# A change to a kernel

A Trainium2 kernel in raw Bass. Each change is traced through the code before it is run; then its result is given, and at the end why.

## The inputs

From the reference program:

~~~python
kernel_name = 'mk_perceiver_d2_seqx_r4_e1a62c'
~~~

The reference program's inputs, by name, type and shape:

~~~text
x: float32 [32, 32, 512]
ctx_512: float32 [32, 257, 128]
L0_xattn_Wq: float32 [2048, 512]
L0_xattn_w_kc_q: float32 [16, 128, 384]
L0_xattn_w_kc_kv: float32 [16, 128, 128]
L0_xattn_W_qr: float32 [16, 384, 64]
L0_xattn_W_kr: float32 [16, 128, 64]
L0_xattn_Wo: float32 [512, 2048]
L0_attn_Wq: float32 [512, 512]
L0_attn_bq: float32 [512]
L0_attn_Wk: float32 [512, 64]
L0_attn_bk: float32 [64]
L0_attn_Wv: float32 [512, 64]
L0_attn_bv: float32 [64]
L0_attn_Wo: float32 [512, 512]
L0_attn_bo: float32 [512]
L0_ffn_SU_ug: float32 [512]
L0_ffn_SU_dp: float32 [2048]
L0_ffn_Wscale_ug: float32 [4096]
L0_ffn_Wscale_dp: float32 [512]
L0_ffn_W_up: float32 [2048, 512]
L0_ffn_W_gate: float32 [2048, 512]
L0_ffn_W_down: float32 [512, 2048]
L1_xattn_Wq: float32 [2048, 512]
L1_xattn_w_kc_q: float32 [16, 128, 384]
L1_xattn_w_kc_kv: float32 [16, 128, 128]
L1_xattn_W_qr: float32 [16, 384, 64]
L1_xattn_W_kr: float32 [16, 128, 64]
L1_xattn_Wo: float32 [512, 2048]
L1_attn_w_qkv: float32 [512, 1536]
L1_attn_w_out: float32 [512, 512]
L1_attn_q_gamma: float32 [32]
L1_attn_k_gamma: float32 [32]
L1_ffn_gate_weight: float32 [32, 512]
L1_ffn_gate_up_proj: float32 [32, 384, 512]
L1_ffn_down_proj: float32 [32, 512, 192]
L1_ffn_layer_alpha: float32 []
~~~

## The kernel

This version passes the check below. Parts that the changes do not touch are left out, as marked.

~~~python
from contextlib import ExitStack
import numpy as np
import concourse.bass as bass
from concourse import mybir
ALU = mybir.AluOpType
ACT = mybir.ActivationFunctionType
F32 = mybir.dt.float32
F32R = mybir.dt.float32r
U32 = mybir.dt.uint32
AX_X = mybir.AxisListType.X
P = 128
BANK = 512
B, S, D = 32, 32, 512
TOK = B * S
NT = TOK // P
# ... lines 16 to 21 left out
AH, DH = 16, 32
# ... lines 23 to 43 left out
    def __init__(self, sem, base=0):
        self.sem, self.base = sem, base
# ... lines 46 to 48 left out
    def wait_ge(self, signal, n):
        value = signal.base + n
        if n > 0 and self.passed.get(id(signal.sem), 0) < value:
            self.e.wait_ge(signal.sem, value)
            self.passed[id(signal.sem)] = value
# ... lines 54 to 56 left out
    def take(self, name, total):
        if name not in self.sems:
            self.sems[name] = self.ctx.enter_context(self.nc.semaphore(f"s_{name}"))
        base = self.total.get(name, 0)
        self.total[name] = base + total
        return Signal(self.sems[name], base)
# ... lines 63 to 70 left out
class Shared:
# ... lines 72 to 75 left out
        banks = ctx.enter_context(nc.psum_tensor("banks", [P, 8, BANK], F32))
        self.psum = lambda first, n=1: banks[:, first:first + n, :].rearrange("p a n -> p (a n)")
# ... lines 78 to 86 left out
        take = self.signals.take
# ... lines 88 to 93 left out
        self.normed = take("normed", 0)
# ... lines 95 to 102 left out
    def statistics(self, dve, g):
# ... lines 104 to 108 left out
        dve.e.tensor_scalar(self.rstd[:, i:i + 1], self.moments[:, i, 1:2], 1e-5, None, ALU.add).then_inc(self.stat.sem, 1)
    def root(self, pool, g):
# ... lines 111 to 122 left out
    def normalise(self, dve, g, use):
# ... lines 124 to 126 left out
        dve.e.tensor_scalar(self.xn[use % 3][:], self.x[:, i, :], self.moments[:, i, 0:1], self.rstd[:, i:i + 1],
                            ALU.subtract, ALU.mult).then_inc(self.normed.sem, 1)
    def turn(self, pe, g, use, bank):
        pe.wait_ge(self.ident_landed, 16)
        pe.wait_ge(self.normed, g + 1)
# ... lines 132 to 137 left out
        self.sh, self.k, self.ap, self.src, self.n = sh, k, ap, src, n
# ... lines 139 to 145 left out
class Stage:
    def __init__(self, sh, number, left):
        self.sh, self.g0, self.left = sh, NT * number, left
        take = sh.signals.take
        self.rows = [sh.add_rows([(sh.turned, self.g0 + i + 1)]) for i in range(NT)]
        self.take = take
# ... lines 152 to 156 left out
    def root(self, pool, i):
# ... lines 158 to 168 left out
class LatentAttention(Stage):
# ... lines 170 to 172 left out
        self.after = None
# ... lines 174 to 180 left out
        sb, take, sh = self.sb, self.take, self.sh
# ... lines 182 to 188 left out
        self.pT = [tuple(sb(f"pT_{v}{i}", [P, LC, BANK], F32R) for v in ("hi", "lo")) for i in range(2)]
        self.kvs = [tuple(sb(f"kvs_{v}{i}", [P, LC, DC], F32R) for v in ("hi", "lo")) for i in range(2)]
# ... lines 191 to 235 left out
    def load_context(self, sp, b):
# ... lines 237 to 241 left out
        sp.e.dma_start(raw[:, LC, :], ctx[b, L - 1:L, :].to_broadcast([P, DC])).then_inc(landed.sem, 16)
    def pool_attention(self, pool):
# ... lines 244 to 246 left out
        for b in range(B + self.LAG_VALUES + BPT):
# ... lines 248 to 250 left out
            if 0 <= t < B:
                kv, (hi, lo) = self.kv[t % 5], self.kvs[t % 2]
                pool.wait_ge(self.mixed, t - 1)
                pool.e.tensor_copy(hi[:], kv[:, 0:LC, :]).then_inc(self.kv_split.sem, 1)
                pool.wait_ge(self.kv_split, 2 * t + 1)
                pool.e.tensor_tensor(lo[:], kv[:, 0:LC, :], hi[:], ALU.subtract).then_inc(self.kv_split.sem, 1)
# ... lines 257 to 261 left out
    def rotate_keys(self, pool, b):
# ... lines 263 to 268 left out
        pool.e.tensor_tensor(dst[:], raw[:], self.kcos[:], ALU.mult).then_inc(self.rope.sem, 1)
        if b:
            pool.wait_ge(self.rope, 5 * (b - 1) + 4)
        pool.e.tensor_tensor(rot[:, :, 0:hw], raw[:, :, hw:DC], self.ksin[:, :, 0:hw], ALU.mult).then_inc(self.rope.sem, 1)
        pool.e.tensor_tensor(rot[:, :, hw:DC], raw[:, :, 0:hw], self.ksin[:, :, hw:DC], ALU.mult).then_inc(self.rope.sem, 1)
        pool.wait_ge(self.rope, 5 * b + 3)
        pool.e.tensor_tensor(dst[:], dst[:], rot[:], ALU.add).then_inc(self.rope.sem, 1)
# ... lines 276 to 337 left out
    def mix(self, pe, b):
        if b == 0:
            pe.wait_ge(self.wn_set, self.FIRST - 1)
        pe.wait_ge(self.ctx_set, b)
        pe.wait_ge(self.pT_hi, 2 * b + 2)
        pe.wait_ge(self.pT_lo, 2 * b + 2)
        pe.wait_ge(self.kv_split, 2 * b + 2)
        accumulate(pe, self.c_bank, [p for c in range(LC) for p in parts(
            cut(self.kvs[b % 2], slice(None), c), cut(self.pT[b % 2], slice(None), c))]).then_inc(self.mixed.sem, 1)
# ... lines 347 to 390 left out
    def vector_attention(self, dve):
        self.queries_done(dve)
        for b in range(B + self.LAG_VALUES + BPT):
# ... lines 394 to 396 left out
            if 0 <= v < B:
                dve.wait_ge(self.mixed, v + 1)
                dve.e.tensor_scalar(self.of_batch(v), self.c_bank, self.kvT[v % 4][:, LC * P:LC * P + 1], None,
                                    ALU.add).then_inc(self.ctx_set.sem, 1)
            if 0 <= t < B:
                for c in range(LC):
                    hi, lo = cut(self.pT[t % 2], slice(None), c)
                    dve.wait_ge(self.pT_hi, 2 * t + c + 1)
                    dve.e.tensor_tensor(lo, self.t_bank[:, c * BANK:(c + 1) * BANK], hi, ALU.subtract).then_inc(self.pT_lo.sem, 1)
# ... lines 406 to 410 left out
            if o >= 0 and o % BPT == BPT - 1:
                i = o // BPT
                dve.wait_ge(self.projected, i + 1)
                dve.e.tensor_tensor(self.sh.x[:, i, :], self.sh.x[:, i, :], self.o_bank, ALU.add).then_inc(self.x_set.sem, 1)
                dve.wait_ge(self.x_set, i + 1)
                self.next_statistics(dve, i)
    def find_peak(self, dve, b):
# ... lines 418 to 425 left out
        dve.e.tensor_scalar(neg, mx, -1.0, 0.0, ALU.mult, ALU.min).then_inc(self.peak.sem, 1)
    def weigh(self, dve, b):
        dst, (sums, tail, rec) = self.prob[b % 3], (self.small[b % 4][:, n, :] for n in (2, 3, 4))
        dve.wait_ge(self.exped, 5 * b + 5)
        dve.e.tensor_tensor(sums, sums, tail, ALU.add).then_inc(self.weighed.sem, 1)
# ... lines 431 to 433 left out
        for r in range(4):
            dve.e.tensor_scalar(dst[:, r, :], dst[:, r, :], rec[:, r:r + 1], None, ALU.mult).then_inc(self.weighed.sem, 1)
class FoldedQueries(LatentAttention):
# ... lines 437 to 441 left out
            self.hT = tuple(sb(f"hT_{v}", [P, KD, TOK], F32R) for v in ("hi", "lo"))
            self.t1 = [sb(f"t1_{i}", [RR, XK]) for i in range(2)]
            self.t2 = [sb(f"t2_{i}", [P, DC]) for i in range(2)]
            self.mq = [tuple(sb(f"mq_{v}{i}", [P, KD * DC], F32R) for v in ("hi", "lo")) for i in range(2)]
# ... lines 446 to 461 left out
        use = self.small_use[n, h]
# ... lines 463 to 497 left out
        bank = self.small_bank(pe, 1, h)
# ... lines 499 to 503 left out
        bank = self.small_bank(pe, 2, h)
# ... lines 505 to 507 left out
        bank = self.small_bank(pe, 3, h)
# ... lines 509 to 543 left out
    def vector(self, dve):
# ... lines 545 to 550 left out
        for h in range(XH + 3):
# ... lines 552 to 567 left out
            if 0 <= f < XH:
                hi, lo = self.mq[f % 2]
                dve.wait_ge(self.mq_hi, f + 1)
                dve.e.tensor_tensor(lo[:], self.sh.psum(4 + self.small_use[3, f] % 2), hi[:], ALU.subtract).then_inc(self.mq_lo.sem, 1)
# ... lines 572 to 580 left out
class RotatedQueries(LatentAttention):
    def __init__(self, sh, name, number, left, arena, left_early):
# ... lines 583 to 586 left out
        with ExitStack() as part:
            sb, take = (lambda n, shape, dt=F32: self.sb(n, shape, dt, part)), self.take
            self.u = [sb(f"u{i}", [P, QC, DC]) for i in range(2)]
            self.qh = [tuple(sb(f"qh_{v}{i}", [P, BANK], F32R) for v in ("hi", "lo")) for i in range(2)]
            self.turn_part = [sb(f"turn_part{i}", [P, 2, BANK]) for i in range(2)]
            self.y = [sb(f"y{i}", [P, QC, BANK]) for i in range(3)]
            self.ws = [tuple(sb(f"ws_{v}{i}", [P, KD * XK + DCQ], F32R) for v in ("hi", "lo")) for i in range(2)]
            self.cosq, self.sinq = sb("cosq", [P, QC, P]), sb("sinq", [P, QC, P])
            self.hT = tuple(sb(f"hT_{v}", [P, KD, TOK], F32R) for v in ("hi", "lo"))
# ... lines 596 to 603 left out
        self.sin_set, self.cos_set = take("sin_set", 2 * n), take("cos_set", 2 * n)
# ... lines 605 to 627 left out
    def rows_early(self, dve, i):
        if i == 0:
            self.begin_early(dve)
            self.kcq_low(dve, 0)
            self.kcq_low(dve, 1)
        self.normalise(dve, i)
        if i:
            self.rows_lo(dve, i - 1)
# ... lines 636 to 665 left out
        accumulate(pe, self.sh.psum(self.ASK), [p for c in range(KD) for p in parts(
            cut(self.ws[h % 2], slice(None), slice(c * XK, (c + 1) * XK)), self.tokens(c, t))]).then_inc(self.asked.sem, 1)
    def fold_u(self, pe, h):
        bank = self.sh.psum(self.SMALL)
# ... lines 670 to 678 left out
    def widen(self, pe, k):
        h, t = self.units[k]
        if k >= 2:
            pe.wait_ge(self.sin_set, 2 * (k - 1))
            pe.wait_ge(self.cos_set, 2 * (k - 1))
# ... lines 684 to 771 left out
    def table(self, ap, n):
        return ap.rearrange("p c (i n) -> p c i n", i=1).to_broadcast([P, n, BANK // P, P])
    def by_tile(self, ap, n):
        return ap.rearrange("p (c i n) -> p c i n", c=n, n=P)
    def rotate(self, dve, k):
# ... lines 777 to 779 left out
        for c in range(2):
            dve.e.tensor_tensor(self.by_tile(self.turn_part[k % 2][:, 1 - c, :], 1), self.by_tile(self.wide(k, c), 1),
                                self.table(self.sinq[:, c:c + 1], 1), ALU.mult).then_inc(self.sin_set.sem, 1)
        dve.wait_ge(self.narrowed, k - 2)
        for c, m in ((0, 2), (2, 1)):
# ... lines 785 to 788 left out
            dve.e.tensor_tensor(self.by_tile(out, m), self.by_tile(self.wide(k, c, m), m),
                                self.table(self.cosq[:, c:c + m], m), ALU.mult).then_inc(self.cos_set.sem, 1)
    def query_lo(self, dve, k):
        hi, lo = self.qh[k % 2]
        dve.wait_ge(self.qh_hi, k + 1)
        dve.e.tensor_tensor(lo[:], self.sh.psum(self.ASK), hi[:], ALU.subtract).then_inc(self.qh_lo.sem, 1)
# ... lines 795 to 799 left out
    def gpsimd(self, pool):
        self.begin(pool)
        for k in range(len(self.units)):
# ... lines 803 to 805 left out
            pool.e.tensor_tensor(self.by_tile(buf[:], 1), self.by_tile(buf[:], 1), self.table(self.sinq[:, 2:3], 1),
                                 ALU.mult).then_inc(self.rest_sin.sem, 1)
            pool.wait_ge(self.sin_set, 2 * k + 2)
            pool.wait_ge(self.cos_set, 2 * k + 1)
            pool.e.tensor_tensor(y[:, 0:2], y[:, 0:2], self.turn_part[k % 2][:],
                                 ALU.add).then_inc(self.pair_set.sem, 1)
            pool.wait_ge(self.rest_sin, k + 1)
            pool.wait_ge(self.cos_set, 2 * k + 2)
            pool.e.tensor_tensor(y[:, 2], y[:, 2], buf[:], ALU.add).then_inc(self.rest_set.sem, 1)
# ... lines 815 to 822 left out
class SelfAttention(Stage):
    def __init__(self, sh, name, number, left, arena, groups, normed, left_early):
        super().__init__(sh, number, left)
        self.name, self.groups, self.normed, self.left_early = name, groups, normed, left_early
        self.tpg, self.kw, self.vw = AT // groups, groups * P, groups * P if normed else groups * DH
        kw, vw, take = self.kw, self.vw, self.take
        def sb(n, shape, dt=F32):
            return arena.enter_context(sh.nc.sbuf_tensor(f"{name}_{n}", shape, dt))
        def row_buffers(n):
            return [tuple(sb(f"hT_{v}{i}", [P, KD, P], F32R) for v in ("hi", "lo")) for i in n]
        def tables():
            self.mask = sb("mask", [P, S])
            if normed:
                self.cosg, self.sing = sb("cosg", [P, 2, DH]), sb("sing", [P, 2, DH])
                self.gam = sb("gam", [P, 4, DH])
# ... lines 838 to 842 left out
        self.w_q, self.w_k, self.w_v = (tuple(sb(f"{key}_{v}", [P, KD, n], F32R) for v in ("hi", "lo"))
                                        for key, n in (("wq", D), ("wk", kw), ("wv", vw)))
        if not normed:
            tables()
        if normed:
            self.sq, self.part_c, self.part_s = ([sb(f"{key}{w}", [P, *shape]) for w in range(2)] for key, shape in (
                ("sq", (D,)), ("part_c", (AH, DH)), ("part_s", (AH, DH))))
        self.hT += row_buffers(range(2, 3))
        self.qkv = [[sb(f"{key}{i}", [P, n]) for i in range(3)] for key, n in (("qn", D), ("kn", kw), ("vn", vw))]
        self.qTb = [sb(f"qTb{i}", [P, AT, P]) for i in range(2)]
        self.pr = [sb(f"pr{i}", [P, AH, S]) for i in range(2)]
# ... lines 854 to 856 left out
        self.tiny = sb("tiny", [P, NT, 8, AH])
        if normed:
            tables()
        self.n_tabs = 9 if normed else 5
# ... lines 861 to 865 left out
        self.tabs_set = take("tabs_set", 2 if normed else 0)
        self.qkv_made = take("qkv_made", 3 * NT)
        if normed:
            self.squared, self.copied = take("squared", 2 * NT), take("copied", 2 * NT)
# ... lines 870 to 876 stand in the diff
        self.qT_set = take("qT_set", NT)
        self.kbd_act, self.kbd_dve = take("kbd_act", 2 * NT), take("kbd_dve", 2 * NT)
        self.vbd_act, self.vbd_dve = take("vbd_act", 8 * NT), take("vbd_dve", 8 * NT)
        self.scored = take("attn_scored", NT)
# ... lines 881 to 883 left out
        self.o_turned = take("pT_hi", NT)
        self.p_turned, self.pT_set = take("p_turned", NT), take("pT_set", NT)
        self.mixed, self.o_set = take("attn_mixed", NT), take("o_set", NT)
        self.projected, self.x_added = take("attn_projected", NT), take("attn_x", NT)
# ... lines 888 to 894 stand in the diff
        self.w = [sh.add_weights(sh.d[f"{name}_{key}"], KD * n, free) for key, n, free in (
            ("wq", D, [(self.w_hi, 1), (self.w_lo, 1)]), ("wk", kw, [(self.w_hi, 2), (self.wk_lo, 1)]),
            ("wv", vw, [(self.w_hi, 3), (self.w_lo, 2)]), ("wo", D, [(self.projected, NT)]))]
        self.w_o = self.w[3].ap[:, 0:KD * D].rearrange("p (k n) -> p k n", k=KD)
# ... lines 899 to 908 left out
                self.turn_use["q", i - 2] = len(self.turn_use)
                self.turn_use["k", i - 2] = len(self.turn_use)
            if 0 <= i - 4 < NT:
                self.turn_use["p", i - 4] = len(self.turn_use)
# ... lines 913 to 922 stand in the diff
        if use:
            kind, n = self.bank7[use - 1]
            if kind == "turn":
                pe.wait_ge(self.h_hi, n + 1)
# ... lines 927 to 932 left out
        use = self.turn_use[what, i]
# ... lines 934 to 942 left out
    def mix_bank(self, what, i):
        return self.sh.psum(5 + self.mix_use[what, i] % 2)
    def mix_free(self, pe, what, i):
        use = self.mix_use[what, i]
# ... lines 947 to 951 left out
                pe.wait_ge(self.o_set, n + 1)
    def q_ready(self, eng, which, i):
        if not self.normed:
            eng.wait_ge(self.qkv_set, 3 * i + which + 1)
# ... lines 956 to 962 stand in the diff
    def turn_early(self, pe, i):
        self.begin_early(pe)
        self.turn_input(pe, i)
    def halves_hi(self, act):
# ... lines 967 to 988 left out
    def sync(self, sp):
# ... lines 990 to 994 left out
        if self.normed:
            for n, g in enumerate(("gq", "gq_roll", "gk", "gk_roll")):
                sp.e.dma_start(self.gam[:, n, :], d[g].to_broadcast([P, DH])).then_inc(self.tabs.sem, 16)
            for n in range(2):
                sp.e.dma_start(self.cosg[:, n, :], d["acos"]).then_inc(self.tabs.sem, 16)
                sp.e.dma_start(self.sing[:, n, :], d["asin"]).then_inc(self.tabs.sem, 16)
        else:
            for key, tile in self.bias.items():
                sp.e.dma_start(tile[:], d[f"{self.name}_{key}"].to_broadcast(list(tile.shape))).then_inc(self.tabs.sem, 16)
        self.w[3].load(sp)
    def tensor(self, pe):
        for i in range(NT + 2):
            if i < NT:
                self.project(pe, i)
            if 0 < i < NT - 1:
# ... lines 1010 to 1023 stand in the diff
            if 0 <= i - 5 < NT:
                self.project_out(pe, i - 5)
# ... lines 1026 to 1044 stand in the diff
        self.turn_values(pe, NT - 1)
        self.after.turn_early(pe, last + 2)
        self.after.ask_early(pe, last + 2)
        self.project_out(pe, NT - 1)
        self.after.transform_early(pe, last + 2)
# ... lines 1050 to 1052 left out
    def project(self, pe, i):
        pe.wait_ge(self.h_hi, i + 1)
        pe.wait_ge(self.h_lo, i + 1)
        for which, (w_, n) in enumerate(((self.w_q, D), (self.w_k, self.kw), (self.w_v, self.vw))):
            pe.wait_ge(self.w_hi, which + 1)
            if which == 1:
                pe.wait_ge(self.wk_lo, 1)
            else:
                pe.wait_ge(self.w_lo, which // 2 + 1)
            if i:
                if not self.normed:
                    pe.wait_ge(self.qkv_set, 3 * (i - 1) + which + 1)
                elif which == 2:
# ... lines 1066 to 1071 stand in the diff
    def spread(self, pe, i):
        for which, what, n, turned in ((0, "q", AT, self.q_turned), (1, "k", self.groups, self.k_turned)):
            bank, src = self.turn_bank(what, i), self.qkv[which][i % 3]
            self.turn_free(pe, what, i)
            self.q_ready(pe, which, i)
# ... lines 1077 to 1080 left out
        bank, qt, kb = self.mix_bank("scores", i), self.qTb[i % 2], self.kbd[i % 2]
# ... lines 1082 to 1090 left out
    def turn_weights(self, pe, i):
        bank, src = self.turn_bank("p", i), self.pr[i % 2]
        self.turn_free(pe, "p", i)
        pe.wait_ge(self.exped, i + 1)
        for t in range(AT):
            ins = pe.e.transpose(bank[:, t * P:(t + 1) * P], src[:, t * HPT:(t + 1) * HPT, :], self.sh.ident[:])
        ins.then_inc(self.p_turned.sem, 1)
    def mix(self, pe, i):
        bank, vb, pt = self.mix_bank("values", i), self.vbd[i % 3], self.pTb[i % 2]
        self.mix_free(pe, "values", i)
        pe.wait_ge(self.vbd_act, 8 * i + 8)
        pe.wait_ge(self.vbd_dve, 8 * i + 8)
        pe.wait_ge(self.pT_set, i + 1)
        for b in range(BPT):
            for t in range(AT):
                ins = pe.e.matmul(bank[b * S:(b + 1) * S, t * P:(t + 1) * P], pt[:, t, b * S:(b + 1) * S],
                                  vb[:, b, t // self.tpg, :], start=True, stop=True)
        ins.then_inc(self.mixed.sem, 1)
    def turn_values(self, pe, i):
        bank = self.mix_bank("values", i)
        pe.wait_ge(self.weighed, i + 1)
        for t in range(AT):
            ins = pe.e.transpose(bank[:, t * P:(t + 1) * P], self.on[:, t * P:(t + 1) * P], self.sh.ident[:])
        ins.then_inc(self.o_turned.sem, 1)
# ... lines 1115 to 1119 left out
                                         for t in range(AT)]).then_inc(self.projected.sem, 1)
    def scalar(self, act):
        self.begin(act)
        for i in range(NT + 5):
            if i < NT and self.normed:
# ... lines 1125 to 1144 stand in the diff
    def by_batch(self, ap):
        return ap.rearrange("p k (b s) -> p k b s", s=S)
    def input_hi(self, act, i):
        self.turned(act, i)
        act.wait_ge(self.qkv_made, 3 * (i - 2))
        act.e.copy(self.by_batch(self.hT[i % 3][0][:]),
                   self.sh.psum(7).rearrange("p (k s b) -> p k b s", k=KD, s=S)).then_inc(self.h_hi.sem, 1)
    def square(self, act, i):
        for w in range(2):
            act.wait_ge(self.qkv_made, 3 * i + w + 1)
# ... lines 1155 to 1157 left out
            act.wait_ge((self.q_turned, self.k_turned)[w], i - 2)
            act.e.copy(self.qkv[w][i % 3][:], self.sh.psum(w)).then_inc(self.copied.sem, 1)
        act.wait_ge(self.qkv_made, 3 * i + 3)
        act.wait_ge(self.vbd_act, 8 * (i - 2))
        act.wait_ge(self.vbd_dve, 8 * (i - 2))
        act.e.copy(self.qkv[2][i % 3][:], self.sh.psum(2)).then_inc(self.v_set.sem, 1)
    def keep_weights(self, act, i):
        act.wait_ge(self.p_turned, i + 1)
        act.wait_ge(self.mixed, i - 1)
        act.e.copy(self.pTb[i % 2][:].rearrange("p t n -> p (t n)"), self.turn_bank("p", i)).then_inc(self.pT_set.sem, 1)
    def keep_values(self, act, i):
        act.wait_ge(self.o_turned, i + 1)
        act.wait_ge(self.projected, i - 1)
        act.e.copy(self.oTb[i % 2][:].rearrange("p t (s b) -> p t b s", s=S),
                   self.mix_bank("values", i).rearrange("p (t b s) -> p t b s", t=AT, s=S)).then_inc(self.o_set.sem, 1)
    def spread_keys(self, act, i):
        act.wait_ge(self.q_turned, i + 1)
        act.wait_ge(self.scored, i - 1)
        act.e.copy(self.qTb[i % 2][:].rearrange("p t n -> p (t n)"), self.turn_bank("q", i)).then_inc(self.qT_set.sem, 1)
        act.wait_ge(self.k_turned, i + 1)
        act.wait_ge(self.cleared, 5)
        for j in range(1, HPT, 2):
            act.e.copy(*self.key_block(i, j)).then_inc(self.kbd_act.sem, 1)
# ... lines 1181 to 1186 left out
    def key_block(self, i, j):
        rows = slice(j * DH, (j + 1) * DH)
        src = self.turn_bank("k", i)[rows, 0:self.groups * P].rearrange("p (t b s) -> p t b s", t=self.groups, s=S)
        return self.kbd[i % 2][rows, :, :, j * S:(j + 1) * S], src
    def value_block(self, i, b, j):
        src = self.qkv[2][i % 3][b * S:(b + 1) * S, :].rearrange("p (t j d) -> p t j d", t=self.groups, d=DH)
        return self.vbd[i % 3][j * S:(j + 1) * S, b, :, j * DH:(j + 1) * DH], src[:, :, j if self.normed else 0, :]
    def vector(self, dve):
        self.begin(dve)
        if self.normed:
            dve.wait_ge(self.tabs, 16 * self.n_tabs)
            dve.e.tensor_tensor(self.cosg[:], self.cosg[:], self.gam[:, 0::2, :], ALU.mult).then_inc(self.tabs_set.sem, 1)
            dve.e.tensor_tensor(self.sing[:], self.sing[:], self.gam[:, 1::2, :], ALU.mult).then_inc(self.tabs_set.sem, 1)
        for i in range(NT + 2):
# ... lines 1201 to 1216 stand in the diff
            if 0 <= i - 3 < NT:
# ... lines 1218 to 1230 stand in the diff
        self.keep_mixed(dve, NT - 1)
        self.add_output(dve, NT - 2)
        self.after.rows_early(dve, last + 2)
        self.add_output(dve, NT - 1)
    def sum_weights(self, dve, i):
        dve.wait_ge(self.exped, i + 1)
        dve.e.tensor_reduce(self.tiny[:, i, 5, :], self.pr[i % 2][:], AX_X, ALU.add).then_inc(self.summed.sem, 1)
        dve.wait_ge(self.summed, 2 * i + 1)
        dve.e.reciprocal(self.tiny[:, i, 6, :], self.tiny[:, i, 5, :]).then_inc(self.summed.sem, 1)
    def add_output(self, dve, i):
        dve.wait_ge(self.projected, i + 1)
        dve.e.tensor_tensor(self.sh.x[:, i, :], self.sh.x[:, i, :], self.sh.psum(7), ALU.add).then_inc(self.x_added.sem, 1)
        dve.wait_ge(self.x_done, i + 1)
        self.next_statistics(dve, i)
    def input_lo(self, dve, i):
        hi, lo = self.hT[i % 3]
        dve.wait_ge(self.h_hi, i + 1)
        dve.e.tensor_tensor(self.by_batch(lo[:]), self.sh.psum(7).rearrange("p (k s b) -> p k b s", k=KD, s=S),
                            self.by_batch(hi[:]), ALU.subtract).then_inc(self.h_lo.sem, 1)
    def add_biases(self, dve, i):
        dve.wait_ge(self.tabs, 16 * self.n_tabs)
        for which, (key, n) in enumerate((("bq", D), ("bk", self.kw), ("bv", self.vw))):
            dve.wait_ge(self.qkv_made, 3 * i + which + 1)
            if which < 2:
                dve.wait_ge((self.q_turned, self.k_turned)[which], i - 2)
# ... lines 1256 to 1258 left out
            dve.e.tensor_tensor(self.qkv[which][i % 3][:], self.sh.psum(which)[:, 0:n], self.bias[key][:],
                                ALU.add).then_inc(self.qkv_set.sem, 1)
    def heads(self, ap):
        return ap.rearrange("p (h d) -> p h d", d=DH)
    def norm_sums(self, dve, i):
        for w in range(2):
            dve.wait_ge(self.squared, 2 * i + w + 1)
            dve.e.tensor_reduce(self.tiny[:, i, w, :], self.heads(self.sq[w][:]), AX_X, ALU.add).then_inc(self.norm_sum.sem, 1)
        dve.wait_ge(self.norm_sum, 3 * i + 2)
        sums = self.tiny[:, i, 0:2, :]
# ... lines 1269 to 1293 stand in the diff
        dve.wait_ge(self.cleared, 5)
        for j in range(0, HPT, 2):
            dve.e.tensor_copy(*self.key_block(i, j)).then_inc(self.kbd_dve.sem, 1)
        self.q_ready(dve, 2, i)
# ... lines 1298 to 1301 left out
    def of_heads(self, ap):
        return ap.rearrange("p (h o) -> p h o", o=1).to_broadcast([P, AH, S])
    def mask_scores(self, dve, i):
        dst, mx = self.pr[i % 2], self.tiny[:, i, 4, :]
# ... lines 1306 to 1308 left out
        dve.e.tensor_tensor(dst[:], self.mix_bank("scores", i).rearrange("p (h s) -> p h s", s=S),
                            self.mask[:].rearrange("p (o s) -> p o s", o=1).to_broadcast([P, AH, S]),
                            ALU.add).then_inc(self.masked.sem, 1)
        dve.wait_ge(self.masked, 2 * i + 1)
        dve.e.tensor_reduce(mx, dst[:], AX_X, ALU.max).then_inc(self.masked.sem, 1)
        if self.normed:
            dve.wait_ge(self.masked, 2 * i + 2)
            dve.e.tensor_tensor(dst[:], dst[:], self.of_heads(mx), ALU.subtract).then_inc(self.shifted.sem, 1)
    def keep_mixed(self, dve, i):
        dve.wait_ge(self.mixed, i + 1)
        dve.wait_ge(self.summed, 2 * i + 2)
        dve.wait_ge(self.o_turned, i)
        dve.e.tensor_tensor(self.heads(self.on[:]), self.heads(self.mix_bank("values", i)), self.of_heads(self.tiny[:, i, 6, :]),
                            ALU.mult).then_inc(self.weighed.sem, 1)
    def gpsimd(self, pool):
        self.begin(pool)
# ... lines 1325 to 1330 stand in the diff
            s = i - 3
            if 0 <= s < NT:
                pr = self.pr[s % 2]
                if not self.normed:
                    pool.wait_ge(self.masked, 2 * s + 2)
                    pool.e.tensor_tensor(pr[:], pr[:], self.of_heads(self.tiny[:, s, 4, :]),
                                         ALU.subtract).then_inc(self.shifted.sem, 1)
            o = i - 5
            if 0 <= o < NT:
                if not self.normed:
                    pool.wait_ge(self.x_added, o + 1)
# ... lines 1342 to 1358 stand in the diff
        self.name, self.left_early, self.left_turning = name, left_early, left_turning
        self.after = None
        take = self.take
        def sb(n, shape, dt=F32):
# ... lines 1363 to 1370 left out
        self.ug = [tuple(sb(f"ug_{v}{i}", [P, KD * P], F32R) for v in ("hi", "lo")) for i in range(3)]
        self.sg = [sb(f"sg{i}", [P, TOK]) for i in range(2)]
        self.hT = tuple(sb(f"hT_{v}", [P, KD, TOK], F32R) for v in ("hi", "lo"))
# ... lines 1374 to 1396 left out
    def butterfly_ops(self, src, dst, stride):
        n = src.shape[1]
        return [(dst[:, at + (stride if op == ALU.subtract else 0), :], src[:, at, :], src[:, at + stride, :], op)
                for at in range(n) if not at & stride for op in (ALU.add, ALU.subtract)]
# ... lines 1401 to 1412 left out
    def rows_early(self, dve, i):
        for t in self.EARLY.get(i - 1, ()):
            self.scale_rows(dve, t)
        for t in self.EARLY.get(i, ()):
            self.normalise(dve, t)
        for t in self.EARLY.get(i - 2, ()):
            self.sum_rows(dve, t)
        for t in self.EARLY.get(i - 2, ()):
            self.rows_lo(dve, t)
# ... lines 1422 to 1434 left out
    def sync(self, sp):
# ... lines 1436 to 1439 left out
        sp.e.dma_start(self.ws_down[:], d["ws_down"].to_broadcast([P, D])).then_inc(self.tabs.sem, 16)
# ... lines 1441 to 1473 left out
    def widen_and_down(self, pe):
# ... lines 1475 to 1494 left out
        for i in range(NT):
# ... lines 1496 to 1498 left out
            if i:
                self.after.turn_early(pe, i - 1)
# ... lines 1501 to 1535 left out
    def vector(self, dve):
# ... lines 1537 to 1544 left out
        dve.e.tensor_tensor(self.su[:], self.ws_up[:], self.su_dp[:], ALU.mult).then_inc(self.scaled.sem, 1)
# ... lines 1546 to 1548 left out
        for a in range(FC):
# ... lines 1550 to 1554 left out
            dve.e.scalar_tensor_tensor(out=self.z[:, a, :], in0=self.unit(2 * a + 1), scalar=self.su[:, a:a + 1],
                                       in1=self.sg[a % 2][:], op0=ALU.mult, op1=ALU.mult).then_inc(self.z_set.sem, 1)
            done = self.sum_down(dve, done, 1, self.down_dve)
        for i in range(NT):
            if i:
                self.after.rows_early(dve, i - 1)
            dve.wait_ge(self.downed, i + 1)
            dve.e.tensor_tensor(self.moved, self.sh.psum(i), self.ws_down[:], ALU.mult).then_inc(self.x_moved.sem, 1)
            dve.wait_ge(self.x_moved, 2 * i + 1)
            dve.e.tensor_tensor(self.sh.x[:, i, :], self.sh.x[:, i, :], self.moved, ALU.add).then_inc(self.x_moved.sem, 1)
            dve.wait_ge(self.x_moved, 2 * i + 2)
            self.next_statistics(dve, i)
    def scale_rows(self, dve, i):
        scale = self.su_ug[:].rearrange("p (k o) -> p k o", o=1).to_broadcast([P, KD, P])
# ... lines 1569 to 1571 left out
        dve.e.tensor_tensor(self.hs[i % 2], self.sh.psum(i % 2).rearrange("p (k n) -> p k n", k=KD), scale,
                            ALU.mult).then_inc(self.h_scaled.sem, 1)
    def sum_rows(self, dve, i):
        rows, half, e, n = self.sums[i % 2], self.half, dve.e, 4 * i
        dve.wait_ge(self.h_kept, i + 1)
        e.tensor_tensor(half[:, 0::2, :], rows[:, 0::2, :], rows[:, 1::2, :], ALU.add).then_inc(self.h_summed.sem, 1)
        e.tensor_tensor(half[:, 1::2, :], rows[:, 0::2, :], rows[:, 1::2, :], ALU.subtract).then_inc(self.h_summed.sem, 1)
        dve.wait_ge(self.h_summed, n + 2)
        e.tensor_tensor(rows[:, 0:2, :], half[:, 0:2, :], half[:, 2:4, :], ALU.add).then_inc(self.h_summed.sem, 1)
# ... lines 1581 to 1599 left out
    def gpsimd(self, pool):
# ... lines 1601 to 1608 left out
        self.after.halves_pool(pool)
        for i in range(NT):
            self.next_root(pool, i)
    def split_up_lo(self, pool, n):
        hi, lo = self.ug[n % 3]
        pool.wait_ge(self.ug_hi, n + 1)
        pool.e.tensor_tensor(lo[:], self.ug_source(n), hi[:], ALU.subtract).then_inc(self.ug_lo.sem, 1)
class Experts(Stage):
# ... lines 1617 to 1621 left out
    NW, NX, NY, AHEAD = 6, 6, 3, 5
# ... lines 1623 to 1627 left out
        take, n = self.take, self.BLOCKS
# ... lines 1629 to 1641 left out
        self.steps, self.before = sb("steps", [P, TOPK]), sb("before", [P, P])
# ... lines 1643 to 1651 left out
        self.blocks, self.first, self.last = sb("blocks", [P, 1]), sb("first", [P, 1]), sb("last", [P, 1])
# ... lines 1653 to 1692 left out
        self.both, self.stored = take("downed", NT), take("cosq_landed", 16 * NT)
# ... lines 1694 to 1707 left out
    def sync(self, sp):
        d = self.sh.d
        x_done, _ = self.left[0]
        sp.e.dma_start(self.sums[1][:, :], d["nothing"]).then_inc(self.x_kept.sem, 16)
# ... lines 1712 to 1716 left out
        sp.e.dma_start(self.alpha[:], d["alpha"].to_broadcast([P, 1])).then_inc(self.tabs.sem, 16)
# ... lines 1718 to 1754 left out
    def lay_counts(self, sp, j):
# ... lines 1756 to 1761 left out
        sp.e.dma_start(self.laid[n % self.NLIM][:], self.counts[bass.ds(e, 1), :].to_broadcast([P, TOK])).then_inc(
            self.laid_in[n % self.NLIM].sem, 16)
    def keep_normed(self, sp, i):
        sp.wait_ge(self.sh.normed, self.g0 + i + 1)
# ... lines 1766 to 1775 left out
    def rows_early(self, dve, i):
        for t in self.EARLY.get(i, ()):
            self.begin_early(dve)
            self.norm_rows(dve, t)
        if i == 10:
            dve.wait_ge(self.tabs, 16 * 10)
            dve.e.tensor_scalar(self.member[:, :, NE:P], self.tri[:, 0:NT * (P - NE)].rearrange("p (i n) -> p i n", i=NT), 0.0,
                                None, ALU.mult).then_inc(self.early_clear.sem, 1)
            dve.e.tensor_scalar(self.same[:, :, 0:1].rearrange("p i o -> p (i o)"), self.places[:, 0:NT], 0.0, None,
                                ALU.mult).then_inc(self.early_clear.sem, 1)
            dve.e.tensor_scalar(self.lane[:], self.places[:, 0:1], -0.5, None, ALU.add).then_inc(self.lane_set.sem, 1)
        if i == 11:
            self.choose(dve, 0)
        if i == 12:
            self.weigh(dve, 0)
# ... lines 1791 to 1806 left out
    def tensor(self, pe):
# ... lines 1808 to 1819 left out
        slot, last = None, None
        for j in range(self.BLOCKS + 1):
            if j < self.BLOCKS:
                last, slot = slot, pe.e.value_load(self.slot_i[0:1, j:j + 1], min_val=0, max_val=self.NW - 1)
                self.hidden(pe, j, slot)
            else:
                last = slot
# ... lines 1827 to 1834 left out
    def turn_tile(self, pe, i):
        self.begin_early(pe)
        pe.wait_ge(self.sh.normed, self.g0 + i + 1)
# ... lines 1838 to 1905 left out
        sh = self.sh
# ... lines 1907 to 1962 left out
    def vector(self, dve):
        sh = self.sh
# ... lines 1965 to 1973 left out
        for j in range(self.BLOCKS + 1):
            if j < self.BLOCKS:
# ... lines 1976 to 1978 left out
                dve.e.scalar_tensor_tensor(out=self.z[j % 2][:], in0=self.gu_bank(j)[:, EI:2 * EI], scalar=self.share[:, j:j + 1],
                                           in1=self.sg[j % 2][:], op0=ALU.mult, op1=ALU.mult).then_inc(self.z_made.sem, 1)
# ... lines 1981 to 1988 left out
        for i in range(NT):
            dve.wait_ge(self.even_back[i], 16)
            dve.e.tensor_tensor(sh.x[:, i, :], sh.x[:, i, :], self.h[:, i, :], ALU.add).then_inc(self.both.sem, 1)
# ... lines 1992 to 1994 left out
    def find_row(self, dve, j):
        found, half, spare = self.found[:, j:j + 1], self.row_f[:, j:j + 1], self.spare[:, j:j + 1]
        dve.wait_ge(self.seen, j + 1)
        dve.e.tensor_scalar(half, found, float(TOK), 0.5, ALU.add, ALU.mult).then_inc(self.row_set.sem, 1)
        dve.e.tensor_scalar(spare, found, float(TOK) - 1.0, self.lane[:, 0:1], ALU.is_ge, ALU.mult).then_inc(self.row_set.sem, 1)
        dve.wait_ge(self.row_set, 4 * j + 2)
        dve.e.tensor_tensor(half, half, spare, ALU.add).then_inc(self.row_set.sem, 1)
        dve.wait_ge(self.row_set, 4 * j + 3)
        dve.e.tensor_copy(self.row[:, j:j + 1], half).then_inc(self.row_set.sem, 1)
    def find_share(self, dve, j):
# ... lines 2005 to 2007 left out
        dve.e.tensor_tensor(self.picked[:], self.is_who[:], self.xg[j % self.NX][:, D:D + NE], ALU.mult).then_inc(self.share_set.sem, 1)
        dve.wait_ge(self.share_set, 3 * j + 2)
        dve.e.tensor_reduce(self.share[:, j:j + 1], self.picked[:], AX_X, ALU.add).then_inc(self.share_set.sem, 1)
        dve.wait_ge(self.share_set, 3 * j + 3)
    def norm_rows(self, dve, i):
        dve.wait_ge(self.sh.rstd_set, self.g0 + i + 1)
        dve.e.tensor_scalar(self.h[:, i, :], self.sh.x[:, i, :], self.sh.moments[:, i, 0:1], self.sh.rstd[:, i:i + 1],
                            ALU.subtract, ALU.mult).then_inc(self.sh.normed.sem, 1)
    def make_plan(self, dve):
# ... lines 2017 to 2034 left out
        e.scalar_tensor_tensor(out=self.limit[:], in0=self.sh.psum(5)[:, 0:self.COLS], scalar=-float(P), in1=self.places[:],
                               op0=ALU.mult, op1=ALU.add).then_inc(self.planned.sem, 1)
# ... lines 2037 to 2043 left out
        e.scalar_tensor_tensor(out=self.fresh_i[:], in0=self.limit[0:1, :], scalar=1.0, in1=self.more[:], op0=ALU.is_lt,
                               op1=ALU.mult).then_inc(self.planned.sem, 1)
# ... lines 2046 to 2100 left out
    def gpsimd(self, pool):
# ... lines 2102 to 2109 left out
        for j in range(self.BLOCKS):
# ... lines 2111 to 2114 left out
            pool.e.indirect_dma_start(self.sums[j % 2][:, :], bass.IndirectOffsetOnAxis(ap=self.row[:, j:j + 1], axis=0),
                                      self.y[j % self.NY][:], None, compute_op=ALU.add).then_inc(self.added[j % 2].sem, 16)
# ... lines 2117 to 2126 left out
        sh = Shared(nc, ctx, d)
# ... lines 2128 to 2134 left out
        first.after = stage(SelfAttention, "L0a", KVH, False, first.mixed_all)
        first.after.after = stage(HadamardFfn, "L0f", first.after.projected_all, first.after.turned_all)
        second = first.after.after.after = stage(RotatedQueries, "L1x", first.after.after.widened)
        second.after = stage(SelfAttention, "L1a", AT, True, second.mixed_all)
        second.after.after = stage(Experts, "L1f", out, second.after.projected_all)
# ... lines 2140 to 2219 left out
def layout(i):
# ... lines 2221 to 2235 left out
        both = np.concatenate([i[g + "w_kc_kv"], wo_t], 2).reshape(XH // OUT_HEADS, OUT_HEADS, P, OUT_PACK)
# ... lines 2237 to 2266 left out
    qkv = i[a + "w_qkv"]
# ... lines 2268 to 2301 left out
~~~

## The check

Each version is built for the chip and then run in the instruction-level simulator with its race detector on. The run must end, and the outputs must be finite and agree with the reference within bounds. A version can fail by a data race, a semaphore race, a deadlock, NaN or inf, wrong values, a read of memory that it has not written, or a refusal by the build. The simulator fills memory that was never written with NaN and refuses most reads of bytes that still belong to an earlier tile.

## Change 1, to the kernel above

~~~diff
--- before.py
+++ after.py
@@ -870,7 +870,7 @@
             self.v_set = take("v_set", NT)
             self.norm_sum, self.norm_root = take("norm_sum", 3 * NT), take("norm_root", NT)
             self.turned_dve, self.turned_pool = take("turned_dve", 4 * NT), take("turned_pool", 4 * NT)
-            self.qk_set = take("qk_set", 2 * NT)
+            self.cos_set = take("qk_set", 2 * NT)
         else:
             self.qkv_set = take("qkv_set", 3 * NT)
         self.q_turned, self.k_turned = take("q_turned", NT), take("k_turned", NT)
@@ -888,7 +888,7 @@
         self.x_biased = take("x_biased", 0 if normed else NT)
         self.x_done = self.x_added if normed else self.x_biased
         self.ends = [(self.x_done, NT)]
-        self.projected_all = [(self.qkv_made, 3 * NT), (self.copied, 2 * NT), (self.v_set, NT), (self.qk_set, 2 * NT)] if normed else [
+        self.projected_all = [(self.qkv_made, 3 * NT), (self.copied, 2 * NT), (self.v_set, NT), (self.turned_dve, 4 * NT)] if normed else [
             (self.qkv_made, 3 * NT), (self.qkv_set, 3 * NT)]
         self.turned_all = [(self.pT_set, NT)]
         self.after = None
@@ -913,10 +913,10 @@
         self.turn_order = list(self.turn_use)
         self.mix_use = {}
         for i in range(NT + 5):
+            if 0 <= i - 5 < NT:
+                self.mix_use["values", i - 5] = len(self.mix_use)
             if 0 <= i - 3 < NT:
                 self.mix_use["scores", i - 3] = len(self.mix_use)
-            if 0 <= i - 5 < NT:
-                self.mix_use["values", i - 5] = len(self.mix_use)
         self.mix_order = list(self.mix_use)
     def bank7_free(self, pe, what, i):
         use = self.bank7.index((what, i))
@@ -956,7 +956,7 @@
         elif which == 2:
             eng.wait_ge(self.v_set, i + 1)
         else:
-            eng.wait_ge(self.qk_set, 2 * i + which + 1)
+            eng.wait_ge(self.turned_dve, 4 * i + 2 * which + 2)
     def begin_early(self, eng):
         for signal, n in self.left_early:
             eng.wait_ge(signal, n)
@@ -1010,14 +1010,14 @@
                 self.turn_input(pe, i + 1)
             if i == 1:
                 self.begin(pe)
+            if 0 <= i - 5 < NT:
+                self.mix(pe, i - 5)
             if 0 <= i - 3 < NT:
                 self.score(pe, i - 3)
             if 0 <= i - 5 < NT:
-                self.mix(pe, i - 5)
+                self.turn_values(pe, i - 5)
             if 0 <= i - 2 < NT:
                 self.spread(pe, i - 2)
-            if 0 <= i - 5 < NT:
-                self.turn_values(pe, i - 5)
             if 0 <= i - 4 < NT:
                 self.turn_weights(pe, i - 4)
             self.after.turn_early(pe, i)
@@ -1026,19 +1026,19 @@
             self.after.ask_early(pe, i)
             self.after.transform_early(pe, i)
         last = NT + 2
+        self.mix(pe, NT - 3)
         self.score(pe, NT - 1)
-        self.mix(pe, NT - 3)
+        self.turn_values(pe, NT - 3)
         self.turn_weights(pe, NT - 2)
         self.after.turn_early(pe, last)
         self.mix(pe, NT - 2)
-        self.turn_values(pe, NT - 3)
-        self.turn_weights(pe, NT - 1)
         self.after.ask_early(pe, last)
         self.project_out(pe, NT - 3)
         self.after.transform_early(pe, last)
+        self.turn_values(pe, NT - 2)
+        self.turn_weights(pe, NT - 1)
         self.after.turn_early(pe, last + 1)
         self.mix(pe, NT - 1)
-        self.turn_values(pe, NT - 2)
         self.after.ask_early(pe, last + 1)
         self.project_out(pe, NT - 2)
         self.after.transform_early(pe, last + 1)
@@ -1066,6 +1066,7 @@
                     pe.wait_ge(self.v_set, i)
                 else:
                     pe.wait_ge(self.copied, 2 * (i - 1) + which + 1)
+                    pe.wait_ge(self.cos_set, 2 * (i - 1) + which + 1)
             accumulate(pe, self.sh.psum(which)[:, 0:n], [p for k in range(KD) for p in parts(
                 cut(self.hT[i % 3], slice(None), k, slice(None)),
                 cut(w_, slice(None), k, slice(None)))]).then_inc(self.qkv_made.sem, 1)
@@ -1125,20 +1126,16 @@
                 self.square(act, i)
             if 0 < i < NT - 1:
                 self.input_hi(act, i + 1)
+            if 0 <= i - 5 < NT:
+                self.keep_values(act, i - 5)
+            if 0 <= i - 2 < NT:
+                self.spread_keys(act, i - 2)
             if 0 <= i - 3 < NT:
                 act.wait_ge(self.shifted, i - 2)
                 pr = self.pr[(i - 3) % 2]
                 act.e.activation(pr[:], pr[:], ACT.Exp, scale=float(DH) ** -0.5).then_inc(self.exped.sem, 1)
-            if 0 <= i - 2 < NT:
-                self.spread_keys(act, i - 2)
-            if 0 <= i - 5 < NT - 3:
-                self.keep_values(act, i - 5)
-            if 0 <= i - 4 < NT - 1:
+            if 0 <= i - 4 < NT:
                 self.keep_weights(act, i - 4)
-            if i >= NT + 2:
-                self.keep_values(act, i - 5)
-            if i == NT + 2:
-                self.keep_weights(act, NT - 1)
             if 0 <= i - 2 < NT:
                 self.spread_values(act, i - 2)
             self.after.keep_early(act, i)
@@ -1201,16 +1198,19 @@
             if i < NT:
                 if self.normed:
                     self.norm_sums(dve, i)
+                    self.turn_cosines(dve, i)
                 else:
                     self.add_biases(dve, i)
             if 0 < i < NT - 1:
                 self.input_lo(dve, i + 1)
+            if 0 <= i - 5 < NT:
+                self.keep_mixed(dve, i - 5)
             if 0 <= i - 3 < NT:
                 self.mask_scores(dve, i - 3)
-            if 0 <= i - 5 < NT:
-                self.keep_mixed(dve, i - 5)
             if 0 <= i - 2 < NT:
                 self.spread_dve(dve, i - 2)
+            if i < NT and self.normed:
+                self.turn_and_norm(dve, i)
             if i + 2 < NT:
                 self.normalise(dve, i + 2)
             self.after.rows_early(dve, i)
@@ -1218,13 +1218,11 @@
                 self.sum_weights(dve, i - 3)
             if 0 <= i - 5 < NT:
                 self.add_output(dve, i - 5)
-            if i < NT and self.normed:
-                self.norm_and_turn(dve, i)
         last = NT + 2
+        self.keep_mixed(dve, NT - 3)
         self.mask_scores(dve, NT - 1)
+        self.after.rows_early(dve, last)
         self.sum_weights(dve, NT - 1)
-        self.keep_mixed(dve, NT - 3)
-        self.after.rows_early(dve, last)
         self.keep_mixed(dve, NT - 2)
         self.add_output(dve, NT - 3)
         self.after.rows_early(dve, last + 1)
@@ -1269,25 +1267,24 @@
         dve.e.tensor_scalar(sums, sums, 1.0 / DH, 1e-6, ALU.mult, ALU.add).then_inc(self.norm_sum.sem, 1)
     def across(self, ap):
         return ap.rearrange("p (o d) -> p o d", o=1).to_broadcast([P, AH, ap.shape[-1]])
-    def norm_and_turn(self, dve, i):
+    def turn_cosines(self, dve, i):
         for w in range(2):
-            q = self.heads(self.qkv[w][i % 3][:])
-            root = self.tiny[:, i, 2 + w, :].rearrange("p (h o) -> p h o", o=1).to_broadcast([P, AH, DH])
-            dve.wait_ge(self.norm_root, i + 1)
-            dve.wait_ge(self.copied, 2 * i + w + 1)
-            dve.e.tensor_tensor(q, q, root, ALU.mult).then_inc(self.turned_dve.sem, 1)
-        for w in range(2):
-            dve.wait_ge(self.turned_dve, 4 * i + w + 1)
+            dve.wait_ge(self.qkv_made, 3 * i + w + 1)
             dve.wait_ge(self.tabs_set, 2)
             if i:
-                dve.wait_ge(self.qk_set, 2 * (i - 1) + w + 1)
-            dve.e.tensor_tensor(self.part_c[w][:], self.heads(self.qkv[w][i % 3][:]), self.across(self.cosg[:, w, :]),
-                                ALU.mult).then_inc(self.turned_dve.sem, 1)
+                dve.wait_ge(self.turned_dve, 4 * (i - 1) + 2 * w + 2)
+            dve.e.tensor_tensor(self.part_c[w][:], self.heads(self.sh.psum(w)), self.across(self.cosg[:, w, :]),
+                                ALU.mult).then_inc(self.cos_set.sem, 1)
+    def turn_and_norm(self, dve, i):
         for w in range(2):
-            dve.wait_ge(self.turned_dve, 4 * i + 2 + w + 1)
+            root = self.tiny[:, i, 2 + w, :].rearrange("p (h o) -> p h o", o=1).to_broadcast([P, AH, DH])
+            dve.wait_ge(self.cos_set, 2 * i + w + 1)
             dve.wait_ge(self.turned_pool, 4 * i + 2 * w + 2)
-            dve.e.tensor_tensor(self.heads(self.qkv[w][i % 3][:]), self.part_c[w][:], self.part_s[w][:],
-                                ALU.add).then_inc(self.qk_set.sem, 1)
+            dve.e.tensor_tensor(self.part_c[w][:], self.part_c[w][:], self.part_s[w][:], ALU.add).then_inc(self.turned_dve.sem, 1)
+            dve.wait_ge(self.norm_root, i + 1)
+            dve.wait_ge(self.turned_dve, 4 * i + 2 * w + 1)
+            dve.wait_ge((self.q_turned, self.k_turned)[w], i - 2)
+            dve.e.tensor_tensor(self.heads(self.qkv[w][i % 3][:]), self.part_c[w][:], root, ALU.mult).then_inc(self.turned_dve.sem, 1)
     def spread_dve(self, dve, i):
         dve.wait_ge(self.k_turned, i + 1)
         dve.wait_ge(self.scored, i - 1)
@@ -1325,6 +1322,16 @@
         pool.e.memset(self.vbd[2][:], 0.0).then_inc(self.cleared.sem, 1)
         for i in range(NT + 5):
             if i < NT and self.normed:
+                hd = DH // 2
+                for w in range(2):
+                    q = self.heads(self.qkv[w][i % 3][:])
+                    pool.wait_ge(self.copied, 2 * i + w + 1)
+                    pool.wait_ge(self.tabs_set, 2)
+                    if i:
+                        pool.wait_ge(self.turned_dve, 4 * (i - 1) + 2 * w + 1)
+                    for lo, hi in ((0, hd), (hd, 0)):
+                        pool.e.tensor_tensor(self.part_s[w][:, :, lo:lo + hd], q[:, :, hi:hi + hd],
+                                             self.across(self.sing[:, w, lo:lo + hd]), ALU.mult).then_inc(self.turned_pool.sem, 1)
                 half = self.sh.power[:].rearrange("p (o h) -> p o h", o=1).to_broadcast([P, 2, AH])
                 pool.wait_ge(self.norm_sum, 3 * i + 3)
                 pool.e.tensor_tensor(self.tiny[:, i, 2:4, :], self.tiny[:, i, 0:2, :], half, ALU.pow).then_inc(self.norm_root.sem, 1)
@@ -1342,17 +1349,6 @@
                     pool.e.tensor_tensor(self.sh.x[:, o, :], self.sh.x[:, o, :], self.bias["bo"][:],
                                          ALU.add).then_inc(self.x_biased.sem, 1)
                 self.next_root(pool, o)
-            if i < NT and self.normed:
-                hd = DH // 2
-                for w in range(2):
-                    q = self.heads(self.qkv[w][i % 3][:])
-                    pool.wait_ge(self.turned_dve, 4 * i + w + 1)
-                    pool.wait_ge(self.tabs_set, 2)
-                    if i:
-                        pool.wait_ge(self.qk_set, 2 * (i - 1) + w + 1)
-                    for lo, hi in ((0, hd), (hd, 0)):
-                        pool.e.tensor_tensor(self.part_s[w][:, :, lo:lo + hd], q[:, :, hi:hi + hd],
-                                             self.across(self.sing[:, w, lo:lo + hd]), ALU.mult).then_inc(self.turned_pool.sem, 1)
 class HadamardFfn(Stage):
     def __init__(self, sh, name, number, left, arena, left_early, left_turning):
         super().__init__(sh, number, left)
~~~

### Trace

1. The hunks, in order.
- 870: `qk_set` renamed `cos_set`, total 2·NT.
- 888: `projected_all` ends on `turned_dve` 4·NT instead of `qk_set`.
- 913: `mix_use` order, values before scores (banks 5, 6).
- 956: `q_ready` waits on `turned_dve`.
- 1010, 1026: TensorE order of mix, score, turn_values, spread, and the tail.
- 1066: `project` also waits on `cos_set`.
- 1125: ScalarE order.
- 1201, 1218: VectorE order; `turn_cosines` early, `turn_and_norm` mid-trip.
- 1269: `turn_cosines` reads `psum(w)` (banks 0, 1) and writes `part_c`; `turn_and_norm` writes `qkv[w]`.
- 1325, 1342: GpSimd sine products move to the top of the trip and wait on `copied`.

2. Counts. NT = 1024/128 = 8. `turned_dve` per tile: add q (4i+1), multiply q (4i+2), add k (4i+3), multiply k (4i+4). `q_ready` waits 4i+2 and 4i+4, the two multiplies that write `qkv`. Total 32 = 4·NT. `cos_set` gets 2 per tile, 16 in all. The arithmetic: scaling by `root` per head commutes with the rotation, so (c+s)·root equals the old value up to rounding.

3. Does VectorE's new read of banks 0 and 1 collide with ScalarE? The Trainium skill, "PSUM — Partial Sum Buffer", states that two engines on one bank and quadrant at once collide, reads against reads included. ScalarE in `square(act, i)` per w: the square (lines 1155–1157, left out), then `act.e.copy(self.qkv[w][i % 3][:], self.sh.psum(w)).then_inc(self.copied.sem, 1)`. `turn_cosines` waits only for `qkv_made`, `tabs_set` and `turned_dve`; it has no wait on `copied`.
- It follows `norm_sums(i)`, which waits `squared` 2i+1 and 2i+2.
- w=0: if the left-out lines increment `squared` before the copy of that w, the ScalarE order is sq0, copy0, sq1, copy1. `squared` 2i+2 comes from sq1, later in ScalarE's strict FIFO than copy0, so bank 0 is at best covered through queue order.
- w=1: copy1 is issued after sq1. VectorE, after `squared` 2i+2, runs one reduce, a small `tensor_scalar`, cosine w=0, then cosine w=1 on `psum(1)`. At i=0: waits `qkv_made` 2, `tabs_set` 2; `copied` 2 is never awaited by VectorE. Copy1 also waits `k_turned` i−2, which from i=3 can delay it. No semaphore orders ScalarE's read of bank 1 against VectorE's read of bank 1.
- The old code read only SBUF here, after `dve.wait_ge(self.copied, 2 * i + w + 1)`; that wait went out with the block.
Finding: an unordered ScalarE-read and VectorE-read of bank 1, on every tile of stage L1a, with both reads falling close in time.

4. TensorE overwriting banks 0, 1. `project(i)` waits `copied` and `cos_set` 2(i−1)+which+1; at i=1, which=1 that is 2, the cosine k read of tile 0. Closed by the added line. The next stage waits `turned_dve` 32, whose adds waited `cos_set` 15 and 16.

5. `qkv[w]` write by `turn_and_norm` against ScalarE's copy and GpSimd's reads. The add waits `turned_pool` 4i+2w+2, and GpSimd waited `copied` 2i+w+1; the multiply waits for the add. Both are ordered. `part_s` rewrite at i waits `turned_dve` 4(i−1)+2w+1, the add that read it. `part_c` rewrite waits 4(i−1)+2w+2, the multiply that read it. GpSimd touches SBUF only, which is legal.

6. Bank assignment under the new `mix_use`. Order: s0 (0), s1 (1), v0 (2), s2 (3), v1 (4), s3 (5), … v5 (12), s7 (13)? Recount: v_n = 2+2n while paired with s_{n+2} = 3+2n, so v5 = 12, s7 = 13, v6 = 14... and v5 pairs with s7, leaving v6 = 14, v7 = 15. Values sit in bank 5, scores in bank 6, s0 in bank 5, v7 in bank 6. Lines 947–950 of `mix_free` are left out; the printed branch waits `o_set` n+1 for an earlier values use. With reuse two places back, mix(n) needs `keep_values(n-1)`, score(m) needs the masking of m−1, mix(7) follows s7.

7. Deadlock, middle trip i. TensorE: project(i), turn_input(i+1), mix(i−5), score(i−3), turn_values(i−5), spread(i−2), turn_weights(i−4), project_out(i−5).
- mix(i−5) needs `pT_set` from ScalarE trip i−1 and `o_set` for i−6, ScalarE trip i−1. Both earlier.
- turn_values(i−5) needs `keep_mixed(i-5)`, VectorE trip i, preceded by norm_sums(i), cosines(i), input_lo(i+1). These need ScalarE's square(i) and input_hi(i+1), both before `keep_values`. Square needs `q_turned` i−2 (spread(i−3), TensorE trip i−1) and `vbd_dve` 8(i−2) (VectorE trip i−1).
- ScalarE keep_values(i−5), then spread_keys(i−2) needs spread(i−2), needing `turned_dve` of tile i−2, done two trips earlier. Exp(i−3) needs mask_scores(i−3), ahead of spread_dve on VectorE.
- turn_and_norm(i) needs GpSimd trip i's top: `copied`, `turned_dve` of i−1, `norm_sum` 3i+3. GpSimd trip i−1 ends with next_root(i−6), needing add_output(i−6) in VectorE trip i−1. In L0a, `shifted` for i−3 comes from GpSimd trip i after `masked`; add_output waits `x_biased` from the same GpSimd trip. No cycle among the printed waits.

8. Tail, i=10 to 12. TensorE: mix5, score7, turn_values5, turn_weights6, mix6, project_out5, turn_values6, turn_weights7, mix7. ScalarE trip 10: keep_values5, exp7, keep_weights6; trip 11: keep_values6, keep_weights7; trip 12: keep_values7. VectorE: keep_mixed5, mask7, sum7, keep_mixed6, add5. mix6 needs keep_weights6, after exp7, after mask7, after score7: satisfied. keep_values6 waits `projected` 5 and turn_values6, which needs keep_mixed6, after sum7. keep_weights7 waits `mixed` 6. mix7 follows. The early hooks of the next stage on TensorE and ScalarE are left out, so their waits cannot be traced.

9. `pr[i%2]`: mask_scores(m) overwrites what turn_weights(m−2) and sum_weights(m−2) read; its waits, lines 1306–1308, are left out. Score(m) on TensorE trip m+3 follows turn_weights(m−2) of trip m+2, as before. `on`: keep_mixed waits `o_turned` i, unchanged. Bank 5: keep_mixed's read precedes turn_values through `weighed`, and keep_values follows `o_turned`.

10. Weighing. Counts, values and the printed wait graph close. The one open fault is step 3: bank 1 read by `turn_cosines` with no ordering to ScalarE's copy of the same bank, first at tile 0 of L1a. It counts only if the check treats a read against a read across engines as a bank conflict; the check names PSUM bank conflicts, and the skill page calls this pairing a collision. Forecast: a data race by bank conflict; a pass is the next likeliest, then a hang in the unseen tail hooks.

Verdict before the run: it fails with a data race (chance of passing: 36 in 100).

### Result

The version failed with a data race.

~~~text
PsumBankConflict: PSUM bank conflict (core 0): DVE READ(banks) and the earlier Activation READ(banks) both use PSUM bank 1, partitions 0-31, and nothing orders them: the earlier instruction is Activation instruction #982 and engine DVE is only synchronized with Activation instructions through #981.
Prior Instruction I-20486 : ACT TensorCopy out=[dt.float32@L1a_kn0_set:[[512, 128], [1, 512]]] in=[dt.float32@banks_set+512:[[4096, 128], [1, 512]]]  update:S[s_copied]++1
Current Instruction I-24725 : DVE TensorTensor wait:S[s_qkv_made]>=26 out=[dt.float32@L1a_part_c1_set:[[512, 128], [1, 512]]] in=[dt.float32@banks_set+512:[[4096, 128], [1, 512]], dt.float32@L1a_cosg_set+32:[[64, 128], [0, 16], [1, 32]]] op=AluOpType.mult  update:S[s_qk_set]++1
~~~

## Trying a fix

Step 3 found it: ACT #982 is tile 0's `copied` copy with w=1, while VectorE is synchronized only through #981. Its `s_qkv_made` wait of 26 is L1a's base 24 plus 2. `turn_cosines` needs `copied` 2i+w+1 before reading either projection bank.

~~~diff
--- before.py
+++ after.py
@@ -1271,4 +1271,5 @@
         for w in range(2):
             dve.wait_ge(self.qkv_made, 3 * i + w + 1)
+            dve.wait_ge(self.copied, 2 * i + w + 1)
             dve.wait_ge(self.tabs_set, 2)
             if i:
~~~

The wait puts each cosine read after ScalarE's copy of that bank; ScalarE's next read there follows `project(i + 1)`, which waits for `cos_set`. Copy i needs `q_turned` or `k_turned` i-2, produced by the preceding TensorE trip, so no printed wait closes a cycle. No count changes. The remaining risk is a second fault in the reordered tail or the left-out hooks of Experts. Chance of passing: 82 in 100.

The patched version passed the check.

The run confirms that `dve.wait_ge(self.copied, 2 * i + w + 1)` removes the reported race and that the reordered tail and hooks pass in simulation; the patched version was not run on a chip. The patch cures the fault. The cosine read of bank 1 now follows ScalarE's copy of that bank, so the two can no longer proceed in either order; the rest of the change stays. For bank 0 the try's "needs" is too strong: ScalarE issues the copy with w=0 before #982, and VectorE was already synchronized through #981, so only the w=1 read was open. The wait on `qkv_made` beside it is kept, though the copy already follows `qkv_made`.

## Why change 1 failed

The rule that decides the case is in the message: two engines use one PSUM bank and quadrant, read against read included, and nothing orders them; the Trainium skill, "PSUM — Partial Sum Buffer", says that two engines on one bank × quadrant at the same time collide, reads against reads included. In the kernel before the change, `norm_and_turn` did not read banks 0 and 1; it read the SBUF copy, after its own wait on `copied`. A chip would raise `PSUM_COLLISION` and could return wrong data when the reads overlap (not run).

The trace in hindsight. Step 3 decided it. It rested on the left-out lines of `square` and assumed the order sq0, copy0, sq1, copy1; the message's instruction counts fit that. One clause of step 10 is false: "the check names PSUM bank conflicts". The check as printed does not name them; only the message does. The doubt in step 10, whether read against read counts, is settled: it does. The patched version keeps the schedule and passed, so the unseen tail hooks did not hang in simulation.

To carry over. When a change moves an engine's read from an SBUF copy to the PSUM bank itself, list every other engine that reads or writes that bank in the same quadrants, and find the semaphore wait, direct or through a chain, that orders the two; waiting on the matmul alone does not order two readers.
